# A change to a kernel

A Trainium2 kernel in Tile for eight cores. Each change is traced through the code before it is run; then its result is given, and at the end why.

## The inputs

From the reference program:

~~~python
kernel_name = 'mk_xattn_ffn_d1_seqx_r4_3e3110'
~~~

The reference program's inputs, by name, type and shape, before any split over the cores:

~~~text
x: bfloat16 [1, 2048, 256]
ctx_1024: bfloat16 [1, 1601, 256]
L0_xattn_Wq: bfloat16 [256, 256]
L0_xattn_bq: bfloat16 [256]
L0_xattn_Wk: bfloat16 [256, 256]
L0_xattn_bk: bfloat16 [256]
L0_xattn_Wv: bfloat16 [256, 256]
L0_xattn_bv: bfloat16 [256]
L0_xattn_Wo: bfloat16 [256, 256]
L0_xattn_bo: bfloat16 [256]
L0_ffn_W_in: bfloat16 [256, 1024]
L0_ffn_b_in: bfloat16 [1024]
L0_ffn_W_out: bfloat16 [1024, 256]
L0_ffn_b_out: bfloat16 [256]
~~~

## The kernel

This version passes the check below.

~~~python
import numpy as np
import ml_dtypes
from concourse import bass, mybir
from concourse.libnrt import PhysicalAddress
from concourse.replica_groups import get_dma_mask_from_physical, logical_to_physical_core_id
F32 = mybir.dt.float32
F32R = mybir.dt.float32r
BF = mybir.dt.bfloat16
ALU = mybir.AluOpType
ACT = mybir.ActivationFunctionType
AX = mybir.AxisListType
MAGIC = 12582912.0
L=2048
def slot_freqs(s):
    if s:
        return [(s+128*k,kind,2.0) for k in range(16) for kind in (0,1)]
    o=[(128*k,0,1.0 if k in(0,8) else 2.0) for k in range(9)]+[(128*k,1,2.0) for k in range(1,8)]
    return o+[(64+128*k,kind,2.0) for k in range(8) for kind in (0,1)]
def make_tables():
    t1=np.arange(128); t2=np.arange(16)
    F1=np.zeros((128,128)); F1inv=np.zeros((128,128))
    for s in range(64):
        if s==0:
            F1[:,0]=1; F1[:,1]=(-1.0)**t1
            F1inv[0]=1; F1inv[1]=(-1.0)**t1
        else:
            F1[:,2*s]=np.cos(2*np.pi*s*t1/128); F1[:,2*s+1]=-np.sin(2*np.pi*s*t1/128)
            F1inv[2*s]=np.cos(2*np.pi*s*t1/128); F1inv[2*s+1]=-np.sin(2*np.pi*s*t1/128)
    G=np.zeros((8,128,2,2,128))
    TA=np.zeros((8,128,2,2,16))
    CT=np.zeros((8,128,2,2,128))
    AB=np.zeros((8,128,2,2,2,16))
    G1=np.zeros((8,128,2,2,8,8)); G2=np.zeros((8,128,2,2,8,8))
    tau1=np.arange(16); tau2=np.arange(128)
    for r in range(8):
        for g in range(2):
            for sl in range(4):
                s=8*r+4*g+sl
                for i,(f,kind,c) in enumerate(slot_freqs(s)):
                    p=32*sl+i
                    w=2*np.pi*f/L
                    for R in range(8):
                        for tp in range(2):
                            th=w*(2*R+tp)
                            k0=16*R+8*g+2*sl
                            if s==0:
                                comp=0 if f%128==0 else 1
                                G[r,k0+comp,g,tp,p]=np.cos(th) if kind==0 else -np.sin(th)
                            elif kind==0:
                                G[r,k0,g,tp,p]=np.cos(th); G[r,k0+1,g,tp,p]=np.sin(th)
                            else:
                                G[r,k0,g,tp,p]=-np.sin(th); G[r,k0+1,g,tp,p]=np.cos(th)
                    CT[r,p,g,0]=np.cos(w*tau2); CT[r,p,g,1]=np.sin(w*tau2)
                    C=np.cos(128*w*tau1); S=np.sin(128*w*tau1)
                    cc=c/L/256
                    if kind==0:
                        TA[r,p,g,0]=cc*C; TA[r,p,g,1]=-cc*S
                    else:
                        sg=1.0 if f<1024 else -1.0
                        TA[r,p,g,0]=sg*cc*S; TA[r,p,g,1]=sg*cc*C
                    AB[r,p,g,0,0]=C; AB[r,p,g,0,1]=-S
                    AB[r,p,g,1,0]=S; AB[r,p,g,1,1]=C
                    for R in range(8):
                        for lp in range(2):
                            th=w*(2*R+lp); ct,st=np.cos(th)*c/L,np.sin(th)*c/L
                            re1,re2=(ct,-st) if kind==0 else (-st,-ct)
                            im1,im2=(st,ct) if kind==0 else (ct,-st)
                            if s==0:
                                comp=0 if f%128==0 else 1
                                G1[r,p,g,lp,R,2*sl+comp]=re1; G2[r,p,g,lp,R,2*sl+comp]=re2
                            else:
                                G1[r,p,g,lp,R,2*sl]=re1; G2[r,p,g,lp,R,2*sl]=re2
                                G1[r,p,g,lp,R,2*sl+1]=im1; G2[r,p,g,lp,R,2*sl+1]=im2
    return F1,F1inv,G,TA,CT,AB,G1,G2
def r11(a):
    u = np.ascontiguousarray(np.asarray(a, np.float32)).view(np.uint32)
    u = (u + np.uint32(0x7FF) + ((u >> np.uint32(12)) & np.uint32(1))) & np.uint32(0xFFFFF000)
    return u.view(np.float32)
def input_shard_spec():
    return {
        "L0_ffn_W_in": (None, ("core_a", "core_b", "hbm")),
        "L0_ffn_W_out": (("core_a", "core_b", "hbm"), None),
    }
def kernel(tc, ins, outs):
    nc = tc.nc
    F1, F1inv, G, TA, CT, ABT, G1, G2 = make_tables()
    bf = lambda a: np.ascontiguousarray(a, dtype=np.float32).astype(ml_dtypes.bfloat16)
    c_f1 = nc.inline_tensor(r11(F1), name="c_f1")
    sel = np.tile(np.eye(16, dtype=np.float32), (8, 1))
    c_id = nc.inline_tensor(np.concatenate([np.eye(128, dtype=np.float32), sel], 1), name="c_id")
    F1invp = F1inv.reshape(8, 2, 8, 128).transpose(1, 0, 2, 3).reshape(128, 128)
    c_f1inv = nc.inline_tensor(bf(F1invp), name="c_f1inv")
    rows = np.zeros((8, 3, 128), np.float32)
    rows[0, 0] = F1[100]
    rows[:, 1:] = F1[:100].sum(0)
    rows[0, 1] += F1[100]
    c_f1r = nc.inline_tensor(r11(rows[:, 0]), name="c_f1r")
    hi = bf(rows.reshape(8, 384))
    lo = bf(rows.reshape(8, 384) - hi.astype(np.float32))
    c_row = nc.inline_tensor(np.stack([hi, lo], 1), name="c_row")
    Gv = G.reshape(8, 8, 2, 8, 2, 2, 128)
    Gn = np.stack([Gv[:, :, g, :, g] for g in range(2)], 0)
    Gn = Gn.transpose(1, 4, 2, 3, 0, 5).reshape(8, 128, 256)
    c_g = nc.inline_tensor(r11(Gn), name="c_g")
    c_pf = nc.inline_tensor(
        np.concatenate(
            [r11(CT.reshape(8, 128, 512)), TA.reshape(8, 128, 64), ABT.reshape(8, 128, 128)], 2
        ).astype(np.float32),
        name="c_pf",
    )
    WC = CT.transpose(0, 4, 2, 3, 1).reshape(8, 128, 512)
    c_pb = nc.inline_tensor(
        bf(np.concatenate([WC, G1.reshape(8, 128, 256), G2.reshape(8, 128, 256)], 2)), name="c_pb"
    )
    x, ctx, out = ins["x"], ins["ctx_1024"], outs[0]
    w = lambda n: ins["L0_xattn_" + n]
    ff = lambda n: ins["L0_ffn_" + n]
    pid = nc.sync.partition_id()
    with (
        tc.sbuf_pool(name="sb", bufs=1) as sb,
        tc.psum_pool(name="psw", bufs=1) as psw,
    ):
        T = lambda shape, dt, name: sb.tile(shape, dt, name=name)
        xt = T([128, 2, 256], BF, "xt")
        ct = T([128, 2, 256], BF, "ct")
        f1 = T([128, 128], F32R, "f1")
        g_r = T([128, 2, 128], F32R, "g_r")
        pf = T([128, 704], F32R, "pf")
        pb = T([128, 1024], BF, "pb")
        cid = T([128, 144], F32, "cid")
        f1inv = T([128, 128], BF, "f1inv")
        wq = T([128, 2, 256], BF, "wq")
        wk = T([128, 2, 256], BF, "wk")
        wv = T([128, 2, 256], BF, "wv")
        wo = T([128, 2, 256], BF, "wo")
        wi = T([128, 2, 128], BF, "wi")
        wu = T([128, 256], BF, "wu")
        f1k = T([101, 128], F32R, "f1k")
        prow = T([2, 3, 128], BF, "prow")
        brow = T([2, 3, 256], BF, "brow")
        binr = T([8, 128], BF, "binr")
        bo_b = T([128, 256], BF, "bo_b")
        bout_b = T([128, 256], BF, "bout_b")
        dk = T([128, 2, 256], F32R, "dk")
        dq = T([128, 2, 256], F32R, "dq")
        dv = T([128, 2, 258], BF, "dv")
        dw = T([128, 8, 512], BF, "dw")
        dc = T([128, 128], F32, "dc")
        da = T([128, 2, 258], BF, "da")
        dm1 = T([1, 8], F32, "dm1")
        dm2 = T([1, 8], F32, "dm2")
        do = T([128, 8, 2, 256], BF, "do")
        ident, sel16 = cid[:, 0:128], cid[:, 128:144]
        ct_r = pf[:, 0:512].rearrange("p (g x t) -> p g x t", g=2, x=2)
        ta = pf[:, 512:576].bitcast(F32).rearrange("p (g f) -> p g f", g=2)
        abt = pf[:, 576:704].bitcast(F32).rearrange("p (g a f) -> p g a f", g=2, a=2)
        wc = pb[:, 0:512].rearrange("t (g x p) -> t g x p", g=2, x=2)
        g1 = pb[:, 512:768].rearrange("p (g f) -> p g f", g=2)
        g2 = pb[:, 768:1024].rearrange("p (g f) -> p g f", g=2)
        eps = T([128, 1], F32, "eps")
        scr = T([128, 8], F32, "scr")
        orow = T([1, 128], BF, "orow")
        ones_f = T([128, 128], F32, "ones_f")
        q15 = T([1, 128], F32, "q15")
        clip = T([1, 1], F32, "clip")
        heat = T([128, 512], BF, "heat")
        nc.vector.memset(eps[:], 1e-5)
        nc.vector.memset(heat[:], 0.0)
        nc.vector.memset(do[:, 1:8, :, :].rearrange("p r l c -> p (r l c)").bitcast(F32), 0.0)
        with tc.manual_schedule(), tc.collective(
            replica_groups=[list(range(8))],
            shared_outs=[dk[:], dq[:], dv[:], dw[:], dc[:], da[:], dm1[:], dm2[:], do[:]],
            sems=14,
        ) as cc:
            sems = iter(list(cc.sems))
            def send(dst, src, **kw):
                sem = next(sems)
                inc = cc.remote_dma_broadcast_einops(dst, src, remote_sem=sem, **kw)
                cc.wait_inc(sem, inc, acquire=[dst])
            E1 = dict(rearrange="R (S g p) c -> S (R p) g c", sizes={"g": 2, "p": 8})
            V, A, PE, PO = nc.vector, nc.scalar, nc.tensor, nc.gpsimd
            mm = PE.matmul
            def warm(n):
                for _ in range(n):
                    mm(p_heat[:], lhsT=heat[:, 0:128], rhs=heat[:], start=True, stop=True)
            dyn = lambda t: t[bass.ds(pid, 1), :, :].rearrange("o p f -> (o p) f")
            wld = lambda n: w(n).rearrange("(k p) c -> p k c", p=128)
            xv = x.rearrange("o (p s) c -> p (o s c)", s=16)
            cv = ctx[0, 0:1600, :].rearrange("(p s) c -> p (s c)", s=16)
            nc.sync.dma_start(out=xt[:].rearrange("p a c -> p (a c)"), in_=xv[:, bass.ds(pid * 512, 512)])
            nc.sync.dma_start(out=ct[0:100, :, :].rearrange("p a c -> p (a c)"), in_=cv[:, bass.ds(pid * 512, 512)])
            nc.sync.dma_start(out=f1k[100:101, :].bitcast(F32), in_=c_f1r[bass.ds(pid, 1), :])
            nc.sync.dma_start(
                out=prow[:].rearrange("o a f -> o (a f)"),
                in_=c_row[bass.ds(pid, 1), :, :].rearrange("o p f -> (o p) f"),
            )
            nc.sync.dma_start(out=g_r[:].rearrange("p g f -> p (g f)").bitcast(F32), in_=dyn(c_g))
            nc.sync.dma_start(out=wv[:], in_=wld("Wv"))
            nc.sync.dma_start(out=wo[:], in_=wld("Wo"))
            nc.sync.dma_start(out=wi[:], in_=ff("W_in").rearrange("(k p) c -> p k c", p=128))
            nc.sync.dma_start(out=wu[:], in_=ff("W_out")[:, :])
            nc.sync.dma_start(out=pf[:].bitcast(F32), in_=dyn(c_pf))
            nc.scalar.dma_start(out=f1[:].bitcast(F32), in_=c_f1[:, :])
            nc.scalar.dma_start(out=f1k[0:100, :].bitcast(F32), in_=c_f1[0:100, :])
            nc.scalar.dma_start(out=cid[:], in_=c_id[:, :])
            PO.dma_start(out=ct[100:101, 0, :], in_=ctx[0, 1600:1601, :])
            for i, n in ((1, "bk"), (0, "bq")):
                PO.dma_start(out=brow[:, i, :], in_=w(n)[:].partition_broadcast(2))
            PO.dma_start(out=brow[:, 2, :], in_=w("bv")[:].partition_broadcast(2))
            V.memset(orow[:], 0.0)
            V.memset(orow[:, 0:1], 128.0)
            V.memset(ones_f[:], 1.0)
            V.memset(q15[:], 1.0 / 32767.0)
            V.memset(clip[:], 1e-8)
            A.activation(scr[:, 0:1], eps[:], ACT.Sqrt)
            nc.scalar.dma_start(out=wk[:], in_=wld("Wk"))
            nc.scalar.dma_start(out=wq[:], in_=wld("Wq"))
            p_heat = psw.tile([128, 512], F32, name="p_heat")
            warm(10)
            st = T([128, 2, 6], F32, "st")
            mv = T([128, 2, 2], F32, "mv")
            sd = T([128, 2], F32, "sd")
            rs = T([128, 2], F32, "rs")
            h = [T([128, 256], F32R, f"h{t}") for t in range(2)]
            ctr = [T([101 - t, 256], F32R, f"ctr{t}") for t in range(2)]
            wkr = T([128, 2, 256], F32R, "wkr")
            wqr = T([128, 2, 256], F32R, "wqr")
            cfr = [T([128, 2, 128], F32R, f"cfr{t}") for t in range(2)]
            uk = [T([128, 256], F32R, f"uk{t}") for t in range(2)]
            hfr = [T([128, 2, 128], F32R, f"hfr{t}") for t in range(2)]
            uq = [T([128, 256], F32R, f"uq{t}") for t in range(2)]
            cfb = T([128, 2, 2, 128], BF, "cfb")
            gb = T([128, 2, 128], BF, "gb")
            idb = T([128, 128], BF, "idb")
            idr = T([128, 128], F32R, "idr")
            woc = T([128, 2, 258], BF, "woc")
            def root(tp):
                A.activation(sd[:, tp : tp + 1], mv[:, tp, 1:2], ACT.Sqrt, bias=eps[:], scale=1.0)
            def norm(tp):
                V.tensor_scalar(
                    out=h[tp][:], in0=xt[:, tp, :], scalar1=mv[:, tp, 0:1], scalar2=rs[:, tp : tp + 1],
                    op0=ALU.subtract, op1=ALU.mult,
                )
            PO.tensor_copy(wkr[:], wk[:])
            PO.tensor_copy(wqr[:], wq[:])
            PO.tensor_copy(idb[:], ident)
            PO.tensor_copy(gb[:], g_r[:].bitcast(F32))
            PO.tensor_copy(idr[:], ident)
            PO.memset(woc[:, :, 256:258], 0.0)
            V.bn_stats(st[:, 0, :], xt[:, 0, :])
            V.bn_aggr(mv[:, 0, :], st[:, 0, :])
            root(0)
            A.copy(ctr[0][:], ct[0:101, 0, :])
            V.bn_stats(st[:, 1, :], xt[:, 1, :])
            V.reciprocal(rs[:, 0:1], sd[:, 0:1])
            V.bn_aggr(mv[:, 1, :], st[:, 1, :])
            root(1)
            A.copy(ctr[1][:], ct[0:100, 1, :])
            norm(0)
            V.reciprocal(rs[:, 1:2], sd[:, 1:2])
            norm(1)
            with tc.psum_pool(name="ps1", bufs=1) as ps1:
                PP = lambda shape, name: ps1.tile(shape, F32, name=name)
                p_uk = [PP([128, 256], f"p_uk{t}") for t in range(2)]
                p_uq = [PP([128, 256], f"p_uq{t}") for t in range(2)]
                p_cf = [PP([128, 2, 128], f"p_cf{t}") for t in range(2)]
                p_hf0 = PP([128, 2, 128], "p_hf0")
                p_hf = [p_hf0, p_cf[0]]
                def dft_x(tp):
                    for dh in range(2):
                        mm(
                            p_hf[tp][:, dh, :], lhsT=h[tp][:, dh * 128 : dh * 128 + 128], rhs=f1[:],
                            start=True, stop=True,
                        )
                    V.tensor_copy(hfr[tp][:], p_hf[tp][:])
                def dft_c(tp):
                    for dh in range(2):
                        mm(
                            p_cf[tp][:, dh, :], lhsT=ctr[tp][:, dh * 128 : dh * 128 + 128],
                            rhs=(f1k[:], f1[0:100, :])[tp], start=True, stop=True,
                        )
                    A.copy(cfr[tp][:], p_cf[tp][:])
                def project(p, tp, src, wr, dst, cp):
                    for dh in range(2):
                        mm(p[tp][:], lhsT=src[tp][:, dh, :], rhs=wr[:, dh, :], start=False, stop=dh == 1)
                    cp(dst[tp][:], p[tp][:])
                def sendkq(d, u, tp):
                    send(d[64 * tp : 64 * tp + 64], u[tp][:], **E1)
                dft_c(0)
                dft_x(0)
                dft_c(1)
                for tp in range(2):
                    mm(p_uq[tp][:], lhsT=orow[:], rhs=brow[0:1, 0, :], start=True, stop=False)
                    mm(p_uk[tp][:], lhsT=prow[:, 1 + tp, :], rhs=brow[:, 1, :], start=True, stop=False)
                V.tensor_copy(cfb[:, :, 0, :], cfr[0][:].bitcast(F32))
                project(p_uk, 0, cfr, wkr, uk, A.copy)
                sendkq(dk, uk, 0)
                dft_x(1)
                project(p_uk, 1, cfr, wkr, uk, A.copy)
                sendkq(dk, uk, 1)
                warm(1)
                V.tensor_copy(cfb[:, :, 1, :], cfr[1][:].bitcast(F32))
                project(p_uq, 0, hfr, wqr, uq, V.tensor_copy)
                sendkq(dq, uq, 0)
                project(p_uq, 1, hfr, wqr, uq, A.copy)
                sendkq(dq, uq, 1)
                PO.memset(pb[:, 0:2], 0.0)
                nc.sync.dma_start(out=pb[:], in_=dyn(c_pb))
                nc.sync.dma_start(out=bo_b[:], in_=w("bo")[:].partition_broadcast(128))
                nc.sync.dma_start(out=bout_b[:], in_=ff("b_out")[:].partition_broadcast(128))
                nc.sync.dma_start(out=f1inv[:], in_=c_f1inv[:, :])
                nc.sync.dma_start(out=binr[:], in_=ff("b_in").rearrange("(j p) -> j p", p=128))
            with tc.psum_pool(name="ps", bufs=1) as ps:
                def P(shape, name, dt=F32, tag="A", bufs=5):
                    return ps.tile(shape, dt, name=name, tag=tag, bufs=bufs)
                wos = T([128, 2], F32, "wos")
                wom = T([128, 2], F32, "wom")
                vfb = T([128, 2, 256], BF, "vfb")
                wsrc = T([128, 256], BF, "wsrc")
                bcol = T([128, 8], F32, "bcol")
                wmine = T([128, 512], BF, "wmine")
                am = T([128, 2], F32, "am")
                sc = T([128, 2], F32, "sc")
                isc = T([128, 2], F32, "isc")
                wtmp = T([128, 2, 256], F32, "wtmp")
                wib = T([128, 256], BF, "wib")
                def scale_w(i, src):
                    V.tensor_reduce(out=am[:, i : i + 1], in_=src, axis=AX.X, op=ALU.max, apply_absolute_value=True)
                    V.tensor_scalar(
                        out=isc[:, i : i + 1], in0=am[:, i : i + 1], scalar1=1e-8, scalar2=1.0 / 127.0,
                        op0=ALU.max, op1=ALU.mult,
                    )
                    V.reciprocal(sc[:, i : i + 1], isc[:, i : i + 1])
                def quant_w(eng, i, src, dst):
                    eng.tensor_scalar(
                        out=wtmp[:, i, :], in0=src, scalar1=sc[:, i : i + 1], scalar2=MAGIC, op0=ALU.mult, op1=ALU.add
                    )
                    eng.tensor_scalar(
                        out=dst, in0=wtmp[:, i, :], scalar1=MAGIC, scalar2=isc[:, i : i + 1],
                        op0=ALU.subtract, op1=ALU.mult,
                    )
                scale_w(1, wu[:])
                V.reduce_sum(wos[:], wo[:], axis=AX.X)
                quant_w(PO, 1, wu[:], wmine[:, 256:512])
                zk = T([128, 2, 256], F32, "zk")
                pq = T([128, 2], F32, "pq")
                junk = T([128, 2, 256], F32, "junk")
                taq = T([128, 2, 32], F32R, "taq")
                p_vf = [P([128, 256], f"p_vf{ch}") for ch in range(2)]
                def values(ch):
                    for dh in range(2):
                        mm(
                            p_vf[ch][:], lhsT=wv[:, dh, ch * 128 : ch * 128 + 128],
                            rhs=cfb[:, dh].rearrange("p t f -> p (t f)"), start=dh == 0, stop=False,
                        )
                    mm(
                        p_vf[ch][:], lhsT=brow[:, 2, ch * 128 : ch * 128 + 128],
                        rhs=prow[:, 1:3, :].rearrange("p t f -> p (t f)"), start=False, stop=True,
                    )
                values(0)
                A.copy(vfb[:, 0, :], p_vf[0][:])
                for g in range(2):
                    p = P([128, 256], f"p_zk{g}")
                    mm(p[:], lhsT=g_r[:, g, :], rhs=dk[:, g, :], start=True, stop=True)
                    A.copy(zk[:, g, :], p[:])
                values(1)
                A.copy(vfb[:, 1, :], p_vf[1][:])
                p_zq = []
                for g in range(2):
                    p = P([128, 256], f"p_zq{g}")
                    mm(p[:], lhsT=g_r[:, g, :], rhs=dq[:, g, :], start=True, stop=True)
                    p_zq.append(p)
                p_wt = P([128, 256], "p_wt", dt=BF, tag="S", bufs=2)
                for k in range(2):
                    PE.transpose(p_wt[:, k * 128 : k * 128 + 128], wi[:, k, :], idb[:])
                A.copy(wsrc[:], p_wt[:])
                warm(3)
                p_c = P([16, 128], "p_c", tag="S", bufs=2)
                for g in range(2):
                    V.tensor_tensor_reduce(
                        out=junk[:, g, :], in0=p_zq[g][:], in1=zk[:, g, :], scale=1.0, scalar=0.0,
                        op0=ALU.mult, op1=ALU.add, accum_out=pq[:, g : g + 1],
                    )
                    if g == 0:
                        A.activation(taq[:, g, :], ta[:, g, :], ACT.Copy, scale=pq[:, g : g + 1])
                        A.activation(scr[:, 1:2], pq[:, 0:1], ACT.Exp, scale=0.0)
                    else:
                        V.tensor_scalar(
                            out=taq[:, g, :], in0=ta[:, g, :], scalar1=pq[:, g : g + 1], scalar2=None, op0=ALU.mult
                        )
                    for xx in range(2):
                        mm(
                            p_c[:], lhsT=taq[:, g, xx * 16 : xx * 16 + 16], rhs=ct_r[:, g, xx, :],
                            start=g == 0 and xx == 0, stop=g == 1 and xx == 1,
                        )
                V.tensor_scalar(out=wom[:], in0=wos[:], scalar1=1.0 / 256, scalar2=None, op0=ALU.mult)
                V.tensor_scalar(out=woc[:, :, 256], in0=wos[:], scalar1=1.0 / 256, scalar2=None, op0=ALU.mult)
                V.tensor_scalar(
                    out=woc[:, 0, 0:256], in0=wo[:, 0, :], scalar1=wom[:, 0:1], scalar2=None, op0=ALU.subtract
                )
                cpart = T([16, 128], F32, "cpart")
                V.tensor_copy(cpart[:], p_c[:])
                send(dc[:], cpart[:], repeat="R p c -> S (R p) c")
                V.tensor_scalar(
                    out=woc[:, 1, 0:256], in0=wo[:, 1, :], scalar1=wom[:, 1:2], scalar2=None, op0=ALU.subtract
                )
                uv = [T([128, 258], BF, f"uv{t}") for t in range(2)]
                for tp in range(2):
                    p_uv = P([128, 258], f"p_uv{tp}")
                    for ch in range(2):
                        mm(
                            p_uv[:], lhsT=vfb[:, ch, tp * 128 : tp * 128 + 128], rhs=woc[:, ch, :],
                            start=ch == 0, stop=ch == 1,
                        )
                    A.copy(uv[tp][:], p_uv[:])
                    send(dv[64 * tp : 64 * tp + 64], uv[tp][:], **E1)
                bom = T([128, 2], F32, "bom")
                boc = T([128, 256], F32, "boc")
                xc = T([128, 2, 258], F32R, "xc")
                nm = T([128, 2], F32, "nm")
                xb = T([128, 2, 256], F32, "xb")
                A.activation(boc[:], bo_b[:], ACT.Copy, scale=1.0 / 256, accum_out=bom[:, 0:1])
                A.mul(bom[:, 1:2], bom[:, 0:1], -1.0)
                A.activation(boc[:], bo_b[:], ACT.Identity, bias=bom[:, 1:2], scale=1.0)
                A.mul(nm[:], mv[:, :, 0], -1.0)
                scale_w(0, wsrc[:])
                quant_w(V, 0, wsrc[:], wib[:])
                warm(2)
                p_s = P([16, 128], "p_s", tag="S", bufs=2)
                mm(p_s[:], lhsT=sel16, rhs=dc[:], start=True, stop=True)
                m16 = T([16, 16], F32, "m16")
                wrk = T([16, 128], F32, "wrk")
                corr = T([16, 128], F32, "corr")
                mblk = T([16, 2, 16, 8], F32, "mblk")
                diag = cid[0:16, 0:16].unsqueeze(2).to_broadcast([16, 16, 8])
                warm(2)
                p_cand = P([128, 2, 128], "p_cand")
                V.max(m16[:, 0:8], p_s[:])
                PO.tensor_tensor(
                    out=mblk[:, 0], in0=m16[:, 0:8].unsqueeze(1).to_broadcast([16, 16, 8]), in1=diag, op=ALU.mult
                )
                PO.memset(xc[:, :, 256:258].bitcast(F32), 0.0)
                for lp in range(2):
                    PO.tensor_tensor(out=xb[:, lp, :], in0=xt[:, lp, :], in1=boc[:], op=ALU.add)
                    PO.tensor_tensor(out=xc[:, lp, 256:257], in0=mv[:, lp, 0:1], in1=bom[:, 0:1], op=ALU.add)
                V.match_replace(wrk[:], m16[:, 0:8], p_s[:], -3.0e38)
                V.max(m16[:, 8:16], wrk[:])
                V.tensor_tensor(
                    out=mblk[:, 1], in0=m16[:, 8:16].unsqueeze(1).to_broadcast([16, 16, 8]), in1=diag, op=ALU.mult
                )
                A.copy(corr[:], p_s[:])
                zv = T([128, 2, 258], BF, "zv")
                p_zv = [P([128, 258], f"p_zv{g}") for g in range(2)]
                for i in range(2):
                    mm(
                        p_cand[:, i, :], lhsT=ones_f[0:16, :], rhs=mblk[:, i].rearrange("k a b -> k (a b)"),
                        start=True, stop=True,
                    )
                p_wb = P([128, 256], "p_wb", dt=BF)
                for k in range(2):
                    PE.transpose(p_wb[:, k * 128 : k * 128 + 128], wib[:, k * 128 : k * 128 + 128], idb[:])
                p_ct = P([128, 16], "p_ct", tag="S", bufs=2)
                PE.transpose(p_ct[:], corr[:], ident[0:16, 0:16])
                warm(1)
                for g in range(2):
                    mm(p_zv[g][:], lhsT=gb[:, g, :], rhs=dv[:, g, :], start=True, stop=True)
                A.copy(wmine[:, 0:256], p_wb[:])
                send(dw[:], wmine[:], repeat="R p c -> S p R c")
                cands = p_cand[:].rearrange("p i c -> p (i c)")
                top = T([128, 16], F32, "top")
                wr2 = T([128, 256], F32, "wr2")
                V.max(top[:, 0:8], cands)
                nmax = T([128, 1], F32, "nmax")
                A.mul(nmax[:], top[:, 0:1], -1.0)
                ex = T([128, 16], F32, "ex")
                A.activation(ex[:], p_ct[:], ACT.Exp, bias=nmax[:], scale=1.0)
                for g in range(2):
                    A.copy(zv[:, g, :], p_zv[g][:])
                for lp in range(2):
                    A.activation(xc[:, lp, 0:256], xb[:, lp, :], ACT.Identity, bias=nm[:, lp : lp + 1], scale=1.0)
                V.match_replace(wr2[:], top[:, 0:8], cands, -3.0e38)
                V.max(top[:, 8:16], wr2[:])
                wts = T([128, 16], BF, "wts")
                zrow = T([128, 1], F32, "zrow")
                V.scalar_tensor_tensor(
                    out=wts[:], in0=p_ct[:], scalar=top[:, 14:15], in1=ex[:], op0=ALU.is_ge, op1=ALU.mult,
                    accum_out=zrow[:],
                )
                warm(3)
                p_gw = P([128, 2, 32], "p_gw", tag="S", bufs=2)
                for g in range(2):
                    for xx in range(2):
                        mm(p_gw[:, g, xx * 16 : xx * 16 + 16], lhsT=wc[:, g, xx, :], rhs=wts[:], start=True, stop=True)
                p_z = P([128, 1], "p_z", tag="S", bufs=2)
                mm(p_z[:], lhsT=ones_f[:], rhs=zrow[:], start=True, stop=True)
                prod = T([128, 4, 32], F32, "prod")
                ab = T([128, 2, 2], F32, "ab")
                ltmp = T([128, 2, 128], BF, "ltmp")
                lz = T([128, 2, 128], BF, "lz")
                ag = T([128, 2, 258], BF, "ag")
                rz = T([128, 1], F32, "rz")
                def spec(g, a):
                    V.tensor_tensor_reduce(
                        out=prod[:, 2 * a + g, :], in0=p_gw[:, g, :], in1=abt[:, g, a, :], scale=1.0, scalar=0.0,
                        op0=ALU.mult, op1=ALU.add, accum_out=ab[:, g, a : a + 1],
                    )
                def lmat(g):
                    V.scalar_tensor_tensor(
                        out=lz[:, g, :], in0=g2[:, g, :], scalar=ab[:, g, 1:2], in1=ltmp[:, g, :],
                        op0=ALU.mult, op1=ALU.add,
                    )
                spec(0, 0)
                spec(1, 0)
                A.activation(ltmp[:, 1, :], g1[:, 1, :], ACT.Copy, scale=ab[:, 1, 0:1])
                spec(0, 1)
                V.tensor_scalar(out=ltmp[:, 0, :], in0=g1[:, 0, :], scalar1=ab[:, 0, 0:1], scalar2=None, op0=ALU.mult)
                spec(1, 1)
                lmat(0)
                V.reciprocal(rz[:], p_z[:])
                lmat(1)
                for g in range(2):
                    p_ag = P([128, 258], f"p_ag{g}")
                    mm(p_ag[:], lhsT=lz[:, g, :], rhs=zv[:, g, :], start=True, stop=True)
                    if g == 1:
                        V.tensor_scalar(out=ag[:, g, :], in0=p_ag[:], scalar1=rz[:], scalar2=None, op0=ALU.mult)
                    else:
                        A.activation(ag[:, g, :], p_ag[:], ACT.Copy, scale=rz[:])
                    send(
                        da[64 * g : 64 * g + 64], ag[:, g, :], rearrange="R (l S p) c -> S (R p) l c",
                        sizes={"l": 2, "p": 8},
                    )
                p_x2 = [P([128, 258], f"p_x2{lp}") for lp in range(2)]
                for lp in range(2):
                    mm(p_x2[lp][:], lhsT=idr[:], rhs=xc[:, lp, :], start=True, stop=False)
                p_bi = P([128, 8], "p_bi", dt=BF, tag="S", bufs=2)
                PE.transpose(p_bi[:], binr[:], idb[0:8, 0:8])
                A.copy(bcol[:], p_bi[:])
                A.activation(scr[:, 2:3], ag[:, 0, 0:1], ACT.Sqrt, scale=0.0)
                warm(3)
                ss = T([128, 2], F32, "ss")
                amx = T([128, 2], F32, "amx")
                for lp in range(2):
                    mm(p_x2[lp][:], lhsT=f1inv[:], rhs=da[:, lp, :], start=False, stop=True)
                def square(lp):
                    A.activation(junk[:, lp, :], p_x2[lp][:, 0:256], ACT.Square, accum_out=ss[:, lp : lp + 1])
                def absmax(lp):
                    V.tensor_reduce(
                        out=amx[:, lp : lp + 1], in_=p_x2[lp][:, 0:256], axis=AX.X, op=ALU.max,
                        apply_absolute_value=True,
                    )
                square(0)
                absmax(1)
                square(1)
                absmax(0)
                warm(4)
                sd2 = T([128, 2], F32, "sd2")
                r2 = T([128, 2], F32, "r2")
                A.activation(sd2[:], ss[:], ACT.Sqrt, bias=eps[:], scale=1.0 / 256)
                A.activation(scr[:, 3:4], sd2[:, 0:1], ACT.Gelu, scale=0.0)
                V.reciprocal(r2[:], sd2[:])
                am1 = T([128, 1], F32, "am1")
                V.tensor_tensor_reduce(
                    out=scr[:, 4:6], in0=amx[:], in1=r2[:], scale=1.0, scalar=0.0, op0=ALU.mult, op1=ALU.max,
                    accum_out=am1[:],
                )
                def amax_send(am, dm, name, between=None):
                    p_b = P([128, 9], name + "b", tag="S", bufs=2)
                    mm(p_b[:, 8:9], lhsT=q15[:], rhs=clip[:], start=True, stop=True)
                    p_t = P([1, 128], name + "t", tag="S", bufs=2)
                    PE.transpose(p_t[:], am[:], ident)
                    if between:
                        between()
                    a1 = T([1, 1], F32, name + "a1")
                    V.reduce_max(a1[:], p_t[:], axis=AX.X)
                    send(dm[:], a1[:], repeat="R p c -> S p (R c)")
                    return p_b
                def amax_get(p_b, dm, name):
                    mm(p_b[:, 0:8], lhsT=q15[:], rhs=dm[:], start=True, stop=True)
                    s = T([128, 1], F32, name + "s")
                    inv = T([128, 1], F32, name + "inv")
                    V.reduce_max(inv[:], p_b[:], axis=AX.X)
                    V.reciprocal(s[:], inv[:])
                    return s, inv
                h2 = T([128, 2, 256], F32, "h2")
                def scale_h2(lp):
                    V.tensor_scalar(
                        out=h2[:, lp, :], in0=p_x2[lp][:, 0:256], scalar1=r2[:, lp : lp + 1], scalar2=None, op0=ALU.mult
                    )
                p_b = amax_send(am1, dm1, "m1", lambda: scale_h2(0))
                scale_h2(1)
                p_ht = [P([128, 256], f"p_ht{ch}") for ch in range(2)]
                for lp in range(2):
                    for ch in range(2):
                        PE.transpose(p_ht[ch][:, lp * 128 : lp * 128 + 128], h2[:, lp, ch * 128 : ch * 128 + 128], ident)
                s1, inv1 = amax_get(p_b, dm1, "m1")
                warm(3)
                htmp = T([128, 2, 256], F32, "htmp")
                hq = T([128, 2, 256], BF, "hq")
                V.tensor_scalar(
                    out=htmp[:, 0, :], in0=p_ht[0][:], scalar1=s1[:], scalar2=MAGIC, op0=ALU.mult, op1=ALU.add
                )
                A.activation(htmp[:, 1, :], p_ht[1][:], ACT.Copy, bias=MAGIC, scale=s1[:])
                V.tensor_scalar(
                    out=hq[:, 0, :], in0=htmp[:, 0, :], scalar1=MAGIC, scalar2=inv1[:], op0=ALU.subtract, op1=ALU.mult
                )
                V.tensor_scalar(
                    out=hq[:, 1, :], in0=htmp[:, 1, :], scalar1=MAGIC, scalar2=inv1[:], op0=ALU.subtract, op1=ALU.mult
                )
                xb2 = T([128, 2, 256], F32, "xb2")
                x2m = T([128, 2], F32, "x2m")
                for lp in range(2):
                    V.tensor_copy(x2m[:, lp : lp + 1], p_x2[lp][:, 256:257])
                    V.scalar_tensor_tensor(
                        out=xb2[:, lp, :], in0=p_x2[lp][:, 0:256], scalar=x2m[:, lp : lp + 1], in1=bout_b[:],
                        op0=ALU.add, op1=ALU.add,
                    )
                hid = T([128, 8, 256], BF, "hid")
                am2 = T([128, 6], F32, "am2")
                for jt in range(8):
                    p_h = P([128, 256], f"p_h{jt}")
                    for ch in range(2):
                        mm(
                            p_h[:], lhsT=dw[:, jt, ch * 128 : ch * 128 + 128], rhs=hq[:, ch, :],
                            start=ch == 0, stop=ch == 1,
                        )
                    A.activation(hid[:, jt, :], p_h[:], ACT.Gelu, bias=bcol[:, jt : jt + 1], scale=1.0)
                    if jt in (1, 3) or jt >= 4:
                        lo, n = (jt, jt - 2) if jt >= 4 else (jt - 1, jt // 2)
                        V.tensor_reduce(
                            out=am2[:, n : n + 1], in_=hid[:, lo : jt + 1, :].rearrange("p a c -> p (a c)"),
                            axis=AX.X, op=ALU.max, apply_absolute_value=True,
                        )
                warm(1)
                am2m = T([128, 1], F32, "am2m")
                V.reduce_max(am2m[:], am2[:], axis=AX.X)
                p_b = amax_send(am2m, dm2, "m2")
                warm(5)
                s2, inv2 = amax_get(p_b, dm2, "m2")
                warm(2)
                hdq = T([128, 8, 2, 128], BF, "hdq")
                hdt = T([128, 8, 2, 128], F32, "hdt")
                hidv = hid[:].rearrange("p j (l t) -> p j l t", l=2)
                p_o = [P([128, 256], f"p_o{lp}") for lp in range(2)]
                def quant_v(lp):
                    for a, b in ((0, 2), (2, 4)):
                        V.tensor_scalar(
                            out=hdt[:, a:b, lp, :], in0=hidv[:, a:b, lp, :], scalar1=s2[:], scalar2=MAGIC,
                            op0=ALU.mult, op1=ALU.add,
                        )
                    for a, b in ((0, 2), (2, 4)):
                        V.tensor_scalar(
                            out=hdq[:, a:b, lp, :], in0=hdt[:, a:b, lp, :], scalar1=MAGIC, scalar2=None,
                            op0=ALU.subtract,
                        )
                def quant_a(lp):
                    for a, b in ((4, 5), (5, 7)):
                        A.activation(hdt[:, a:b, lp, :], hidv[:, a:b, lp, :], ACT.Copy, bias=MAGIC, scale=s2[:])
                        A.activation(hdq[:, a:b, lp, :], hdt[:, a:b, lp, :], ACT.Copy, bias=-MAGIC, scale=1.0)
                def quant_p(lp):
                    a, b = 7, 8
                    PO.tensor_scalar(
                        out=hdt[:, a:b, lp, :], in0=hidv[:, a:b, lp, :], scalar1=s2[:], scalar2=MAGIC,
                        op0=ALU.mult, op1=ALU.add,
                    )
                    PO.tensor_scalar(
                        out=hdq[:, a:b, lp, :], in0=hdt[:, a:b, lp, :], scalar1=MAGIC, scalar2=None, op0=ALU.subtract
                    )
                def ffn2(lp):
                    for n, jt in enumerate((0, 1, 4, 2, 3, 5, 6, 7)):
                        mm(p_o[lp][:], lhsT=hdq[:, jt, lp, :], rhs=dw[:, jt, 256:512], start=n == 0, stop=n == 7)
                def finish(lp):
                    V.scalar_tensor_tensor(
                        out=do[:, 0, lp, :], in0=p_o[lp][:], scalar=inv2[:], in1=xb2[:, lp, :],
                        op0=ALU.mult, op1=ALU.add,
                    )
                for lp in range(2):
                    quant_v(lp)
                    quant_a(lp)
                    quant_p(lp)
                    ffn2(lp)
                for lp in range(2):
                    finish(lp)
                so = [next(sems) for lp in range(2)]
                for arm in tc.SwitchCoreId([mybir.EngineType.Pool], n=128):
                    node = arm.node_id_4
                    me = arm.logical % 8
                    phys = lambda r: logical_to_physical_core_id(arm.logical - me + r, node)
                    masks = [get_dma_mask_from_physical(phys(r), phys(0)) for r in range(1, 8)]
                    total = sum(bin(m).count("1") for m in masks)
                    peer = PhysicalAddress.from_phys(phys(0), node_id=node)
                    for lp in range(2):
                        if me:
                            cc.remote_dma(
                                do[:, me, lp, :], do[:, 0, lp, :], remote_sem=so[lp], pid=peer.pnc,
                                routing_id=peer.rid, dma_engine_mask=masks[me - 1],
                            )
                        else:
                            cc.wait_inc(so[lp], total, acquire=[do[:, 1:8, lp, :]])
        ov = out.rearrange("o (p r l) c -> (o p) r l c", r=8, l=2)
        for lp in range(2):
            nc.sync.dma_start(out=ov[:, :, lp, :], in_=do[:, :, lp, :])
~~~

## The check

Each version is built for the chip and then run in the instruction-level simulator with its race detector on. The run must end, and the outputs must be finite and agree with the reference within bounds. A version can fail by a data race, a semaphore race, a deadlock, NaN or inf, wrong values, a read of memory that it has not written, or a refusal by the build. The simulator fills memory that was never written with NaN and refuses most reads of bytes that still belong to an earlier tile. Tile gives a tile its slot at its first write; tiles of one tag take their slots in the order in which the code first writes them, while other ready work may be reordered; a deadlock over slots is found when the kernel is built.

## Change 1, to the kernel above

~~~diff
--- before.py
+++ after.py
@@ -166,7 +166,6 @@
         heat = T([128, 512], BF, "heat")
         nc.vector.memset(eps[:], 1e-5)
         nc.vector.memset(heat[:], 0.0)
-        nc.vector.memset(do[:, 1:8, :, :].rearrange("p r l c -> p (r l c)").bitcast(F32), 0.0)
         with tc.manual_schedule(), tc.collective(
             replica_groups=[list(range(8))],
             shared_outs=[dk[:], dq[:], dv[:], dw[:], dc[:], da[:], dm1[:], dm2[:], do[:]],
@@ -606,16 +605,9 @@
                 V.tensor_scalar(
                     out=hq[:, 1, :], in0=htmp[:, 1, :], scalar1=MAGIC, scalar2=inv1[:], op0=ALU.subtract, op1=ALU.mult
                 )
-                xb2 = T([128, 2, 256], F32, "xb2")
-                x2m = T([128, 2], F32, "x2m")
-                for lp in range(2):
-                    V.tensor_copy(x2m[:, lp : lp + 1], p_x2[lp][:, 256:257])
-                    V.scalar_tensor_tensor(
-                        out=xb2[:, lp, :], in0=p_x2[lp][:, 0:256], scalar=x2m[:, lp : lp + 1], in1=bout_b[:],
-                        op0=ALU.add, op1=ALU.add,
-                    )
+                PO.memset(do[:, 1:8, :, :].rearrange("p r l c -> p (r l c)").bitcast(F32), 0.0)
                 hid = T([128, 8, 256], BF, "hid")
-                am2 = T([128, 6], F32, "am2")
+                am2 = T([128, 8], F32, "am2")
                 for jt in range(8):
                     p_h = P([128, 256], f"p_h{jt}")
                     for ch in range(2):
@@ -624,17 +616,24 @@
                             start=ch == 0, stop=ch == 1,
                         )
                     A.activation(hid[:, jt, :], p_h[:], ACT.Gelu, bias=bcol[:, jt : jt + 1], scale=1.0)
-                    if jt in (1, 3) or jt >= 4:
-                        lo, n = (jt, jt - 2) if jt >= 4 else (jt - 1, jt // 2)
-                        V.tensor_reduce(
-                            out=am2[:, n : n + 1], in_=hid[:, lo : jt + 1, :].rearrange("p a c -> p (a c)"),
-                            axis=AX.X, op=ALU.max, apply_absolute_value=True,
-                        )
-                warm(1)
+                    V.tensor_reduce(
+                        out=am2[:, jt : jt + 1], in_=hid[:, jt, :], axis=AX.X, op=ALU.max,
+                        apply_absolute_value=True,
+                    )
+                warm(4)
                 am2m = T([128, 1], F32, "am2m")
+                V.tensor_copy(scr[:, 6:7], do[:, 7, 1, 255:256])
                 V.reduce_max(am2m[:], am2[:], axis=AX.X)
                 p_b = amax_send(am2m, dm2, "m2")
-                warm(5)
+                xb2 = T([128, 2, 256], F32, "xb2")
+                x2m = T([128, 2], F32, "x2m")
+                for lp in range(2):
+                    V.tensor_copy(x2m[:, lp : lp + 1], p_x2[lp][:, 256:257])
+                    V.scalar_tensor_tensor(
+                        out=xb2[:, lp, :], in0=p_x2[lp][:, 0:256], scalar=x2m[:, lp : lp + 1], in1=bout_b[:],
+                        op0=ALU.add, op1=ALU.add,
+                    )
+                warm(3)
                 s2, inv2 = amax_get(p_b, dm2, "m2")
                 warm(2)
                 hdq = T([128, 8, 2, 128], BF, "hdq")
@@ -678,24 +677,22 @@
                     quant_a(lp)
                     quant_p(lp)
                     ffn2(lp)
+                ov = out.rearrange("o (p r l) c -> (o p) r l c", r=8, l=2)
                 for lp in range(2):
                     finish(lp)
-                so = [next(sems) for lp in range(2)]
-                for arm in tc.SwitchCoreId([mybir.EngineType.Pool], n=128):
-                    node = arm.node_id_4
-                    me = arm.logical % 8
-                    phys = lambda r: logical_to_physical_core_id(arm.logical - me + r, node)
-                    masks = [get_dma_mask_from_physical(phys(r), phys(0)) for r in range(1, 8)]
-                    total = sum(bin(m).count("1") for m in masks)
-                    peer = PhysicalAddress.from_phys(phys(0), node_id=node)
-                    for lp in range(2):
+                    arrived = next(sems)
+                    for arm in tc.SwitchCoreId([mybir.EngineType.Pool], n=128):
+                        node = arm.node_id_4
+                        me = arm.logical % 8
+                        phys = lambda r: logical_to_physical_core_id(arm.logical - me + r, node)
+                        masks = [get_dma_mask_from_physical(phys(r), phys(0)) for r in range(1, 8)]
                         if me:
+                            peer = PhysicalAddress.from_phys(phys(0), node_id=node)
                             cc.remote_dma(
-                                do[:, me, lp, :], do[:, 0, lp, :], remote_sem=so[lp], pid=peer.pnc,
+                                do[:, me, lp, :], do[:, 0, lp, :], remote_sem=arrived, pid=peer.pnc,
                                 routing_id=peer.rid, dma_engine_mask=masks[me - 1],
                             )
                         else:
-                            cc.wait_inc(so[lp], total, acquire=[do[:, 1:8, lp, :]])
-        ov = out.rearrange("o (p r l) c -> (o p) r l c", r=8, l=2)
-        for lp in range(2):
-            nc.sync.dma_start(out=ov[:, :, lp, :], in_=do[:, :, lp, :])
+                            total = sum(bin(m).count("1") for m in masks)
+                            cc.wait_inc(arrived, total, acquire=[do[:, 1:8, lp, :]])
+                    nc.sync.dma_start(out=ov[:, :, lp, :], in_=do[:, :, lp, :])
~~~

### Trace

1. Hunks in order.
 - The Vector memset of `do[:, 1:8]` ahead of the collective is removed.
 - The `xb2`/`x2m` block leaves its place before the `hid` loop. A Pool memset of `do[:, 1:8]` stands there instead. `am2` grows from 6 to 8 columns.
 - The `hid` loop reduces each `jt` into its own column of `am2`. Warm counts change. `V.tensor_copy(scr[:, 6:7], do[:, 7, 1, 255:256])` is added. The `xb2` block now follows `amax_send(am2m, dm2, "m2")`, which keeps the `p_x2` PSUM tiles (tag A) alive longer.
 - The final gather becomes, per `lp`: `finish`, `arrived = next(sems)`, a Pool switch, and the store to `ov`, now inside the collective.

2. The removed memset had two roles: giving `do[:, 1:8]` bytes on cores 1 to 7 before the store reads them, and zeroing core 0's slots before peers write them. The new memset uses the same view: 7*2*256 = 3584 bf16, bitcast to 1792 fp32. It writes SBUF, and the Trainium skill's GPSIMD page lists `memset` among that engine's operations. Between the old place and the new one no line reads `do`. The first reader, `do[:, 7, 1, 255:256]`, follows the memset and lies in it (r = 7, lp = 1, last column). Slice 0 is written by `finish(lp)` before each store. No byte is read unwritten.

3. Can a peer's `cc.remote_dma(do[:, me, lp, :], ...)` land on core 0 before core 0's memset, which would then erase it? This is the largest new risk, because no entry to the collective now separates the two.
 - On core 0 the copy into `scr[:, 6:7]` reads memset bytes, so Vector waits for the Pool instruction's completion. That completion covers all eight Q7 cores and landed writes, not just issue.
 - `V.reduce_max(am2m[:], am2[:])` comes next on Vector. VectorE's queue is strict FIFO, so it starts after the copy has started, and the copy started only once the memset was complete.
 - `am2m` feeds `PE.transpose(p_t[:], am[:], ident)`, then `a1`, then `send(dm[:], a1[:], ...)`. Core 0's contribution to `dm2` therefore leaves after its memset.
 - Each peer waits `cc.wait_inc(sem, inc, acquire=[dst])` for the whole `dm2`, eight values with core 0's among them. Then `amax_get` yields `s2`, the quantizers yield `hdq`, `ffn2` yields `p_o`, `finish` writes `do[:, 0, lp]`, and the remote DMA reads that.
 Every link is a data dependence, a semaphore wait or, from the copy to `reduce_max`, Vector's queue order, so the peer's write is ordered behind the memset for both values of lp.

4. Does the new copy make a cycle? The Pool memset has no operand to wait for. The `dm2` broadcast stands after it, as does `quant_p`. Any earlier wait for `dm1` depends on `am1`, which precedes everything here. The Vector copy waits only on Pool. `scr` has eight columns, and column 6 is used by no other line; 4:6 went to the `am1` reduction. The chain runs forward only.

5. PSUM slots of tag A, five of them. Before the loop the live tiles are `p_x2[0]`, `p_x2[1]`, `p_ht[0]`, `p_ht[1]`; the `p_ag` tiles have been read. Both `p_x2` now stay live past the loop. `p_h0` takes the fifth slot. The `htmp` lines written before the loop read `p_ht[0]` and `p_ht[1]`, so their slots serve `p_h1` and `p_h2`. `p_h3` needs `p_h0`'s slot, freed by the Gelu for jt = 0, already written; likewise through `p_h7`, which reuses the slot of `p_h4`.
 Would slots handed out strictly by rotation matter? Counting first writes from `p_vf0` = 0 gives `p_x2[0]` = 14 and `p_h1` = 19, the same index modulo 5. Then `p_h1` would wait for a read that lies behind the loop, a deadlock. Slots, however, come from a pool of free ones, so a released `p_ht` slot serves. After the loop, `xb2` frees both `p_x2` before `ffn2` first writes `p_o`. Tag S still holds only `p_b` and `p_t` together, within two.

6. Values of the moved block: `p_x2` is not written after its `stop=True` matmul with `da`, and `h2` and the squares only read it. `bout_b` is loaded long before. `xb2` is first read in `finish`, which is later still. The warm matmuls write `p_heat`, a bank of its own, so Vector's late reads of `p_x2` meet no other engine in that bank: results are unchanged.

7. `am2`: jt = 0 writes column 0, jt = 3 column 3, jt = 7 column 7, so all eight are written before `reduce_max`. Each covers 256 columns of its own `hid[:, jt, :]`. The maximum of the eight equals the former maximum of six groups.

8. Semaphores: `dk` 2, `dq` 2, `dc` 1, `dv` 2, `dw` 1, `da` 2, `dm1` 1, `dm2` 1 make 12. Two calls for `arrived` make 14, equal to `sems=14`. Each lp has its own semaphore on all cores, so lp = 1 arrivals cannot satisfy the lp = 0 wait. `total` still sums the masks of r = 1 to 7.

9. Does the early store read `do` too soon? For lp = 0 on core 0, `cc.wait_inc(arrived, total, acquire=[do[:, 1:8, lp, :]])` precedes the store and names its bytes; slice 0 depends on `finish(0)`. On the other cores the store depends on the memset and `finish`. Peers may meanwhile deliver lp = 1, which the lp = 0 store does not touch. `finish(1)` writes `do[:, 0, 1, :]`, disjoint from the bytes the first remote DMA and store read. No wait for lp = 0 on core 0 depends on a peer waiting for core 0 after `dm2`. How dependencies leave a switch arm is not printed; the final store previously consumed the same `acquire` form.

10. Weighing: the riskiest new access is the Pool memset against peers' remote writes, and it is closed by `V.tensor_copy(scr[:, 6:7], do[:, 7, 1, 255:256])` ahead of the `dm2` exchange. The longer life of `p_x2` leaves three slots for the loop, which is enough with free-pool allocation. No fault was found on the printed lines; the forecast is a pass, with slot allocation as the residual doubt.

Verdict before the run: it passes the check (chance of passing: 82 in 100).

### Result

The version passed the check.

## Why change 1 passed

A near version failed with a data race:

~~~text
concourse.bass_interp.WorkerRaceCondition: Worker process crashed during simulation: 1 (exit code 1)
Worker 1 raised bass_rust.RaceCondition: Multi-core race on do_130: prior op issued by core 0, current op issued by core 4 (detected on core 0)
WRITE(do_130) without proper synchronization with prior op WRITE(do_130) which is core 0 Pool instruction #25, but this WRITE is only synchronized with core 0 Pool instructions through #24.
Prior Instruction I-525 :  PL Memset out=[dt.float32@do_130_set+256:[[2048, 128], [1, 1792]]] mode=Const constant=0  update:S[Pool_88]++1 layer=timed_kernel
[cut]
~~~

From that version to this one:

~~~diff
--- before.py
+++ after.py
@@ -623,4 +623,5 @@
                 warm(4)
                 am2m = T([128, 1], F32, "am2m")
+                V.tensor_copy(scr[:, 6:7], do[:, 7, 1, 255:256])
                 V.reduce_max(am2m[:], am2[:], axis=AX.X)
                 p_b = amax_send(am2m, dm2, "m2")
~~~

The risk is core 0's late Pool memset of `do[:, 1:8]` against the peers' `cc.remote_dma` writes into those bytes. It is kept right by `V.tensor_copy(scr[:, 6:7], do[:, 7, 1, 255:256])`. Reading memset bytes, it makes Vector wait for the memset's completion. `V.reduce_max(am2m[:], am2[:])` stands behind it in Vector's strict FIFO queue (skill page), and `am2m` feeds `p_t`, `a1` and the `dm2` push. A peer's `p_b` matmul reads `dm2`, so it waits for the full count of 16, core 0's share included. From there `s2`, `hdq`, `p_o` and `finish` lead to the remote write.

The near version lacks only that copy. Its message names the prior write, core 0 Pool instruction #25, the Memset at `do_130_set+256` with 1792 fp32 per partition (1792 = 7\*2\*256/2). Core 4's write was synchronized only through #24, so no edge carried the memset's completion into `dm2`. The current instruction is cut off, and is likely core 4's `cc.remote_dma`.

The rule, from the message and the code: a peer's write must follow a completion that the exchange it waits on actually carries. In the kernel before the change the memset was a Vector one before the collective.

On a chip. No chip run of this version is shown, and a pass in the simulator leaves that open.

The trace in hindsight. Step 3 decided it, naming the memset-to-remote-write pair and the copy that closes it, as the near version confirms. One false step there: "Each peer waits `cc.wait_inc(sem, inc, acquire=[dst])`" is wrong, since that call only declares the count. The peer's matmul reading `dm` in `amax_get` waits, which leaves the order intact. The recounts hold: `p_x2[0]` is 14 and `p_h1` is 19, six former `am2` groups, 12 sends plus 2 making 14. Step 5 rested on a builder's choice; the pass fits slots taken from a free pool, and not the deadlock that strict rotation in the written order would give. Step 9's unprinted switch-arm doubt is settled by the join rule: a dependent after it waits for the largest arm total.

To carry over. When clearing a buffer that peers write remotely is moved later and onto another engine, trace whether the clear's completion, not its place in the code, feeds the exchange that the peers' writes depend on.
